# Rescheduling of a macaron MoE / SSM / MoE kernel: expert step order, split normalisation, tail order of the state-space block, and PE warm-up

A Trainium2 kernel in raw Bass, reviewed for correctness before it was run.

## The reference

~~~python
import numpy as np
import jax
import jax.numpy as jnp
def _softmax(x, axis=-1):
    return jax.nn.softmax(x, axis=axis)
def _gelu(x):
    return jax.nn.gelu(x, approximate=True)
def _silu(x):
    return jax.nn.silu(x)
def _sigmoid(x):
    return jax.nn.sigmoid(x)
def _layernorm(x, axis=-1, eps=1e-05):
    m = jnp.mean(x, axis=axis, keepdims=True)
    v = jnp.var(x, axis=axis, keepdims=True)
    return (x - m) / jnp.sqrt(v + eps)
def _scatter_add(tgt, idx, src, axis=0):
    return tgt.at[idx].add(src)
def _segment_sum(src, seg, n):
    return jax.ops.segment_sum(src, seg, n)
kernel_name = 'mk_macaron_d1_jaxref_r8_5de910'
def setup_inputs(seed: int=0):
    np.random.seed(seed)
    _w = jnp.asarray
    def _L0_attn_setup():
        import jax, jax.numpy as jnp
        import numpy as np
        BATCH, SEQ, D_MODEL, STATE_DIM = (8, 256, 128, 128)
        def _cayley_circulant_eigenvalues(a_params, n):
            half_n = n // 2
            a_full = jnp.zeros((n,), dtype=a_params.dtype)
            a_full = a_full.at[1:half_n].set(a_params[:half_n - 1])
            a_full = a_full.at[half_n + 1:].set(-a_params[:half_n - 1][::-1])
            omega = jnp.fft.fft(a_full).imag
            w2 = omega * omega
            denom = 1.0 + w2
            return ((1.0 - w2) / denom + 1j * (-2.0 * omega / denom)).astype(jnp.complex64)
        key = jax.random.key(seed)
        k1, k2, k3, k4 = jax.random.split(key, 4)
        u = jax.random.normal(k1, (BATCH, SEQ, D_MODEL), dtype=jnp.float32)
        a_params = jax.random.normal(k2, (STATE_DIM // 2,), dtype=jnp.float32) * 0.1
        B_w = jax.random.normal(k3, (STATE_DIM, D_MODEL), dtype=jnp.float32) / np.sqrt(D_MODEL).astype(np.float32)
        C_w = jax.random.normal(k4, (D_MODEL, STATE_DIM), dtype=jnp.float32) / np.sqrt(STATE_DIM).astype(np.float32)
        D = jnp.zeros((D_MODEL,), dtype=jnp.float32)
        return {'u': u, 'a_params': a_params, 'B_w': B_w, 'C_w': C_w, 'D': D}
    _L0_attn_in = _L0_attn_setup()
    def _L0_ffn_setup():
        import jax, jax.numpy as jnp
        import numpy as np
        B, S, D = (4, 256, 128)
        E = 8
        F = 512
        T = B * S
        CAP = 160
        key = jax.random.key(seed)
        k1, k2, k3, k4 = jax.random.split(key, 4)
        inputs = jax.random.normal(k1, (B, S, D), dtype=jnp.float32)
        gate_w = jax.random.normal(k2, (D, E), dtype=jnp.float32) / np.sqrt(D)
        w1 = jax.random.normal(k3, (E, D, F), dtype=jnp.float32) / np.sqrt(D)
        w2 = jax.random.normal(k4, (E, F, D), dtype=jnp.float32) / np.sqrt(F)
        return {'inputs': inputs, 'gate_w': gate_w, 'w1': w1, 'w2': w2}
    _L0_ffn_in = _L0_ffn_setup()
    _d = {'L0_attn_u': _L0_attn_in['u'], 'L0_attn_a_params': _L0_attn_in['a_params'], 'L0_attn_B_w': _L0_attn_in['B_w'], 'L0_attn_C_w': _L0_attn_in['C_w'], 'L0_attn_D': _L0_attn_in['D'], 'L0_ffn_gate_w': _L0_ffn_in['gate_w'], 'L0_ffn_w1': _L0_ffn_in['w1'], 'L0_ffn_w2': _L0_ffn_in['w2']}
    _x0 = _d['L0_attn_u']
    _d['L0_attn_u'] = jax.random.normal(jax.random.fold_in(jax.random.key(seed), 1), (8, 512, 128), dtype=_x0.dtype)
    del _x0
    return _d
def reference(L0_attn_u, L0_attn_a_params, L0_attn_B_w, L0_attn_C_w, L0_attn_D, L0_ffn_gate_w, L0_ffn_w1, L0_ffn_w2):
    def _L0_attn_ref(u, a_params, B_w, C_w, D):
        import jax, jax.numpy as jnp
        import numpy as np
        BATCH, SEQ, D_MODEL, STATE_DIM = (8, 256, 128, 128)
        def _cayley_circulant_eigenvalues(a_params, n):
            half_n = n // 2
            a_full = jnp.zeros((n,), dtype=a_params.dtype)
            a_full = a_full.at[1:half_n].set(a_params[:half_n - 1])
            a_full = a_full.at[half_n + 1:].set(-a_params[:half_n - 1][::-1])
            omega = jnp.fft.fft(a_full).imag
            w2 = omega * omega
            denom = 1.0 + w2
            return ((1.0 - w2) / denom + 1j * (-2.0 * omega / denom)).astype(jnp.complex64)
        n = B_w.shape[0]
        lambdas = _cayley_circulant_eigenvalues(a_params, n)
        Bu = jnp.einsum('bsd,nd->bsn', u, B_w)
        def step(h, bu_t):
            Wh = jnp.fft.ifft(lambdas * jnp.fft.fft(h.astype(jnp.float32))).real.astype(h.dtype)
            h_new = Wh + bu_t
            return (h_new, h_new)
        h0 = jnp.zeros((u.shape[0], n), dtype=u.dtype)
        _, hs = jax.lax.scan(step, h0, jnp.swapaxes(Bu, 0, 1))
        y = jnp.einsum('sbn,dn->bsd', hs, C_w) + D * u
        return y
    def _L0_ffn_ref(inputs, gate_w, w1, w2):
        import jax, jax.numpy as jnp
        import numpy as np
        B, S, D = (4, 256, 128)
        E = 8
        F = 512
        T = B * S
        CAP = 160
        tokens = inputs.reshape(-1, D)
        logits = tokens @ gate_w
        probs = jax.nn.softmax(logits, axis=-1)
        expert_idx = jnp.argmax(probs, axis=-1)
        mask1 = jax.nn.one_hot(expert_idx, E, dtype=tokens.dtype)
        pos = (jnp.cumsum(mask1, axis=0) - 1.0).astype(jnp.int32)
        sec_mask = mask1[:, :, None] * jax.nn.one_hot(pos, CAP, dtype=tokens.dtype)
        combine_weights = probs[:, :, None] * sec_mask
        expert_input = jnp.einsum('tec,td->ecd', sec_mask, tokens)
        h = jax.nn.relu(jnp.einsum('ecd,edf->ecf', expert_input, w1))
        expert_output = jnp.einsum('ecf,efd->ecd', h, w2)
        out = jnp.einsum('tec,ecd->td', combine_weights, expert_output)
        return out.reshape(inputs.shape)
    x = L0_attn_u
    x = x + 0.5 * _L0_ffn_ref(_layernorm(x, axis=-1), L0_ffn_gate_w, L0_ffn_w1, L0_ffn_w2)
    x = x + _L0_attn_ref(_layernorm(x, axis=-1), L0_attn_a_params, L0_attn_B_w, L0_attn_C_w, L0_attn_D)
    x = x + 0.5 * _L0_ffn_ref(_layernorm(x, axis=-1), L0_ffn_gate_w, L0_ffn_w1, L0_ffn_w2)
    return x
_drawn_inputs = setup_inputs
def setup_inputs(seed=0):
    import zlib
    import numpy as np
    out = dict(_drawn_inputs(seed))
    spreads = {'L0_attn_D': (0.0, 0.8)}
    factors = {}
    for name, (base, spread) in spreads.items():
        noise = np.random.default_rng([zlib.crc32(name.encode()), seed]).standard_normal(out[name].shape)
        drawn = base * np.exp(spread * noise) if base else spread * noise
        out[name] = jnp.asarray(drawn.astype(out[name].dtype))
    for name, factor in factors.items():
        out[name] = (out[name] * factor).astype(out[name].dtype)
    return out
~~~

## The kernel before

This version passed the check below.

Parts that the change does not touch are left out, as marked.

~~~python
import concourse.bass as bass
from concourse import mybir
from contextlib import ExitStack
def macaron_moe_ssm_kernel(nc, x_in, x_turned, a_params, b_w, c_w, c_w_turned, d_skip, gate_w, w1, w2,
                           const_center, const_early, const_late, out):
    F32, F16, BF16, I16, I32, U32 = (mybir.dt.float32, mybir.dt.float16, mybir.dt.bfloat16, mybir.dt.int16,
                                     mybir.dt.int32, mybir.dt.uint32)
    ALU, ACT, AX = mybir.AluOpType, mybir.ActivationFunctionType, mybir.AxisListType.X
    NB, SEQ, D = x_in.shape
    E, _, F = w1.shape
    P = 128
    T = NB * SEQ
    TB = SEQ // P
    NG = SEQ // TB
    PITCH = D + E
    NT = T // P
    CAP = 160
    SLOTS = E * CAP
    NS = SLOTS // P
    FC = F // P
    HC = FC // 2
    Q = 32
    SW = 64
    NSTRIP = SLOTS // SW
    PIECES = [[(0, NB)], [(0, NB // 2), (NB // 2, NB)]]
    LAST = NB - 1
    TURNED = [(0, 4), (4, NB)]
    HALF = NT // 2
    RANKS = [2, 6]
    SKIP = 2.0 * T
    EPS = 1e-5
    ctx = ExitStack()
    with ctx:
        def sb(name, shape, dt=F32):
            return ctx.enter_context(nc.sbuf_tensor(name, shape, dt))
        def sem(name):
            return ctx.enter_context(nc.semaphore(name))
        pair = [ctx.enter_context(nc.psum_tensor(f"pair{i}", [P, 1024], F32)) for i in range(4)]
# ... lines 39 to 71 left out
        xt = sb("xt", [P, T])
        x1 = sb("x1", [P, NT, D])
        x2 = sb("x2", [P, NT, D])
        xT = sb("xT", [P, 2, SEQ])
        lgT = sb("lgT", [P, 2, SEQ])
# ... lines 77 to 133 left out
        ssd = sb("ssd", [P, 4, TB])
        srs = sb("srs", [P, 2, TB])
        snb = sb("snb", [P, 2, TB])
        u = sb("u", [P, 2, TB, D])
        uT = sb("uT", [P, 2, SEQ])
# ... lines 139 to 146 left out
        x1_dram = nc.dram_tensor("x1_scratch", [T, D], F32, kind="Internal").ap()
# ... lines 148 to 163 left out
        gate_ps, gate_sb, omega_ps = sem("gate_ps"), sem("gate_sb"), sem("omega_ps")
        cg_ps, cg_sb, bh_ps, x0_sb, gh_ps, gg_sb = (sem(n) for n in ("cg_ps", "cg_sb", "bh_ps", "x0_sb", "gh_ps",
                                                                      "gg_sb"))
        xj_r, vt_ps, vt_sb, k_ps, k_sb, k0_sb, gate_parts, out_table, turns = (
            sem(n) for n in ("xj_r", "vt_ps", "vt_sb", "k_ps", "k_sb", "k0_sb", "gate_parts", "out_table", "turns"))
        logits = sem("logits")
        lgT_ps, lgT_sb = sem("lgT_ps"), sem("lgT_sb")
        def piece(n, k):
            return n * len(PIECES[0]) + k
        def hot_parts(n, k):
            t0, t1 = (b * TB for b in PIECES[n][k])
            return [(t0, (t0 + t1) // 2), ((t0 + t1) // 2, t1)]
        def parts_before(n, k):
            return sum(len(hot_parts(m, j)) for m in range(2) for j in range(len(PIECES[m])) if (m, j) < (n, k))
        marked, ranked, rank_read, hot, placed, indexed = (sem(n) for n in ("marked", "ranked", "rank_read", "hot",
                                                                            "placed", "indexed"))
        w1c_ps, w1c_sb = sem("w1c_ps"), sem("w1c_sb")
        rated, slotT_ps, slotT_sb, slot_logits = (sem(n) for n in ("rated", "slotT_ps", "slotT_sb", "slot_logits"))
        gsd_r, lg_r, pe_r = (sem(n) for n in ("gsd_r", "lg_r", "pe_r"))
        h_ps, h_sb, eo_ps, eo_sb, row_ps, row_sb = (sem(n) for n in ("h_ps", "h_sb", "eo_ps", "eo_sb", "row_ps",
                                                                     "row_sb"))
        svar, ssd_r, snb_r, u_r = (sem(n) for n in ("svar", "ssd_r", "snb_r", "u_r"))
        uT_ps, uT_sb, v_ps, vq_sb, va_r, vb_r, z_r = (sem(n) for n in ("uT_ps", "uT_sb", "v_ps", "vq_sb", "va_r",
                                                                       "vb_r", "z_r"))
        first_table, first_ps, u_half = sem("first_table"), sem("first_ps"), sem("u_half")
        zc_r, zs_r, state_r, lag_ps, y_ps, y_read, x2_r = (sem(n) for n in ("zc_r", "zs_r", "state_r", "lag_ps",
                                                                            "y_ps", "y_read", "x2_r"))
        def y_pair(b):
            return pair[b % 2][:, :].rearrange("p (h c) -> p h c", h=2)
        def y_of(b):
            return y_pair(b)[:, :, E:E + 2 * PITCH].rearrange("p h (r c) -> p h r c", c=PITCH)
        first = bank[5][:, 256:256 + 2 * TB * E].rearrange("p (k r e) -> p k r e", k=2, e=E)
        def experts_before(j):
            return -(-(j + 1) * P // CAP)
        def tiles_before(e):
            return -(-(e + 1) * CAP // P)
        def steps(text):
            return [(word[0], int(word[1])) for word in text.split()]
        pe_steps = steps("i0 x1 i1 x2 u0 i2 d0 i3 u1 i4 l0 l1 u2 i5 d1 i6 i7 l2 l3 l4 l5 u3 i8 i9 d2 l6 l7 l8 l9 "
                         "u4 o0 o1 d3 u5 o2 o3 d4 o4 u6 o5 d5 u7 o6 d6 o7 d7 o8 o9")
        dve_steps = steps("i0 i1 i2 i3 i4 d0 i5 i6 i7 i8 d1 i9 d2 l0 f0 o0 o1 d3 p5 "
                          "o2 o3 d4 p6 o4 o5 d5 o6 d6 o7 d7 o8 o9")
        act_steps = steps("i0 i1 u0 i2 i3 u1 i4 u2 i5 i6 i7 u3 i8 i9 g0 e0 u4 u5 u6 u7")
        block = ctx.enter_context(nc.Block())
        @block.sync
        def _(sp):
            sp.dma_start(center[:, :], const_center).then_inc(d_center, 16)
            for b in range(NB):
                sp.dma_start(xt[:, b * SEQ:(b + 1) * SEQ], x_turned[:, b * SEQ:(b + 1) * SEQ]).then_inc(d_xt[b], 16)
            sp.dma_start(bw[:, :], b_w).then_inc(d_bw, 16)
            sp.dma_start(cw[:, :], c_w).then_inc(d_cw, 16)
            sp.dma_start(cwT[:, 0:D], c_w_turned).then_inc(d_cwT, 16)
            sp.dma_start(cl[:, :], const_late).then_inc(d_late, 16)
            for i in range(2):
                h = slice(i * E // 2, (i + 1) * E // 2)
                sp.dma_start(w1s[:, h, :], w1[h].rearrange("e d f -> d e f")).then_inc(d_w1[i], 16)
                for e in range(i * E // 2, (i + 1) * E // 2):
                    sp.dma_start(w2s[:, e, :, :], w2[e].rearrange("(c p) d -> p c d", p=P)).then_inc(d_w2[i], 16)
            sp.dma_start(x1_dram, x_rows).then_inc(d_fill, 16)
            sp.wait_ge(d_fill, 16)
            sp.wait_ge(d_scatter, 16 * NS)
            for b in range(NB):
                sp.dma_start(x1[:, b * TB:(b + 1) * TB, :], tiles(x1_dram, b)).then_inc(d_x1[b], 16)
            for b in range(NB):
                sp.wait_ge(x2_r, b + 1)
                sp.dma_start(tiles(out_rows, b), x2[:, b * TB:(b + 1) * TB, :]).then_inc(d_out, 16)
            sp.wait_ge(d_out, 16 * NB)
            sp.wait_ge(d_scatter, 16 * NS * 2)
        @block.gpsimd
        def _(pool):
            links = [0]
            def link(ins):
                links[0] += 1
                ins.then_inc(pool_chain, 1)
                pool.wait_ge(pool_chain, links[0])
            nc.gpsimd.memset(eps[:, :], EPS).then_inc(eps_set, 1)
            for n in range(2):
                for mask in restart[n]:
                    link(nc.gpsimd.memset(mask[:, :, :], 1.0))
                    nc.gpsimd.memset(mask[:, :, 0:1], 0.0)
            pool.wait_ge(d_early, 16)
            nc.gpsimd.tensor_copy(rev_bf[:, :], rev)
            nc.gpsimd.tensor_copy(before_bf[:, :], before_p)
            nc.gpsimd.tensor_copy(after_bf[:, :], after_p)
            nc.gpsimd.tensor_copy(ident_bf[:, :], ident).then_inc(pool_set, 1)
            nc.gpsimd.tensor_copy(strip_no[:, :, :], iota_strip.unsqueeze(2).broadcast_to([P, NSTRIP, NT]))
            nc.gpsimd.tensor_copy(token_half[:, :], token_code).then_inc(pool_set, 1)
            nc.gpsimd.memset(xg[:, :, :], 0.0).then_inc(pool_set, 1)
            pool.wait_ge(gate_sb, 1)
            nc.gpsimd.tensor_copy(eye_gate[:, 0:D], ident)
            nc.gpsimd.tensor_copy(eye_gate[:, D:PITCH], gate_c[:, 0:E])
            nc.gpsimd.tensor_copy(tab[:, 0:E], gate_c[:, 0:E])
            nc.gpsimd.tensor_copy(tab0[:, PITCH:PITCH + E], gate_c[:, 0:E]).then_inc(gate_parts, 1)
            def gather(n):
                pool.wait_ge(indexed, n + 1)
                pool.wait_ge(pool_set, 3)
                if n == 1:
                    pool.wait_ge(d_out, 16 * NB)
                    pool.wait_ge(row_sb, NS)
                for j in range(NS):
                    pool.indirect_dma_start(xg[:, j, :], None, (x_rows, out_rows)[n],
                                            bass.IndirectOffsetOnAxis(ap=tok[:, j:j + 1], axis=0),
                                            bounds_check=T - 1, oob_is_err=False).then_inc(d_gather[j], 16)
            def scatter(n):
                if n == 0:
                    pool.wait_ge(d_fill, 16)
                for j in range(NS):
                    pool.wait_ge(row_sb, n * NS + j + 1)
                    pool.indirect_dma_start((x1_dram, out_rows)[n],
                                            bass.IndirectOffsetOnAxis(ap=tok[:, j:j + 1], axis=0),
                                            xnew[:, j, :], None,
                                            bounds_check=T - 1, oob_is_err=False).then_inc(d_scatter, 16)
            def first_tables():
                pool.wait_ge(k0_sb, 1)
                link(nc.gpsimd.memset(tg[:, :, :, :], 0.0))
                for k in range(TB):
                    nc.gpsimd.tensor_copy(tg[:, k, 0, k * E:].rearrange("p (j e) -> p j e", e=E),
                                          tab[:, E:E + PITCH * (TB - k)].rearrange("p (j c) -> p j c", c=PITCH)
                                          [:, :, D:PITCH])
                    ins = nc.gpsimd.tensor_copy(tg[:, k, 1, k * E:(k + 1) * E], gate_c[:, 0:E])
                ins.then_inc(first_table, 1)
            def turn_other_half(b):
                pool.wait_ge(vq_sb, b + 1)
                if b >= 1:
                    pool.wait_ge(z_r, b)
                nc.gpsimd.tensor_tensor(vb[:, :], vq[:, :], st[:, 0:NG], ALU.mult).then_inc(vb_r, 1)
            def turn_cosine(b):
                pool.wait_ge(z_r, b + 1)
                if b >= 1:
                    pool.wait_ge(state_r, b)
                nc.gpsimd.tensor_tensor(zc[:, :], z[:, 0:NG], ct[:, 0:NG], ALU.mult).then_inc(zc_r, 1)
            gather(0)
            scatter(0)
            first_tables()
            pool.wait_ge(turns, 1)
            for i in range(NB):
                turn_other_half(i)
# ... lines 301 to 304 left out
        def _(act):
# ... lines 306 to 321 left out
            act.wait_ge(gh_ps, 1)
            nc.scalar.copy(gg[:, :, :], bank[4][:, 0:2 * PITCH].rearrange("p (k c) -> p k c", k=2)).then_inc(gg_sb, 1)
            def copy_w1(e):
                act.wait_ge(w1c_ps, e + 1)
# ... lines 326 to 328 left out
            def slots(n):
# ... lines 330 to 341 left out
                for kind, i in act_steps:
# ... lines 343 to 347 left out
                        nc.scalar.activation(table_load[:, 1:2], eps[:, 0:1], ACT.Exp)
                    elif kind == "e":
                        act.wait_ge(lg_r, n + 1)
                        nc.scalar.activation(pe_[:, :, :], lg[:, :, :], ACT.Exp).then_inc(pe_r, 1)
                    else:
                        relu(i)
            slots(0)
            act.wait_ge(vt_ps, 1)
            nc.scalar.copy(vt[:, :, :], bank[5][:, :].rearrange("p (j f) -> p j f", j=TB)).then_inc(vt_sb, 1)
            act.wait_ge(k_ps, 1)
            nc.scalar.copy(tab[:, E + PITCH:E + 2 * PITCH], bank[4][:, PITCH:2 * PITCH])
            nc.scalar.copy(tab[:, E + 2 * PITCH:E + 4 * PITCH], bank[6][:, 0:2 * PITCH]).then_inc(k_sb, 1)
            def turned_part(b):
                act.wait_ge(v_ps, b + 1)
                if b >= 1:
                    act.wait_ge(vb_r, b)
                v = bank[5][:, 0:NG]
                nc.scalar.copy(vq[0:P // 2, :], v[P // 2:P, :])
                nc.scalar.copy(vq[P // 2:P, :], v[0:P // 2, :]).then_inc(vq_sb, 1)
            def copy_uT(b):
                act.wait_ge(uT_ps, b + 1)
                if b >= 2:
                    act.wait_ge(lag_ps, b - 1)
                nc.scalar.copy(uT[:, b % 2, :], bank[4][:, :]).then_inc(uT_sb, 1)
            def deviation(b):
                act.wait_ge(svar, b + 1)
                if b >= 4:
                    act.wait_ge(y_read, b - 3)
                nc.scalar.activation(ssd[:, b % 4, :], smv[:, b % 2, :, 1], ACT.Sqrt, bias=eps[:, 0:1]).then_inc(ssd_r, 1)
            def normalise(b):
                act.wait_ge(snb_r, b + 1)
                if b >= 2:
                    act.wait_ge(uT_ps, b - 1)
                for c in range(TB // 2 if b == 0 else TB):
                    ins = nc.scalar.activation(u[:, b % 2, c, :], x1[:, b * TB + c, :], ACT.Identity,
                                               bias=snb[:, b % 2, c:c + 1], scale=srs[:, b % 2, c:c + 1])
                ins.then_inc(u_r, 1)
            deviation(0)
            normalise(0)
            deviation(1)
            copy_uT(0)
            normalise(1)
            turned_part(0)
            for i in range(NB):
                if i + 1 < NB:
                    copy_uT(i + 1)
                if i + 2 < NB:
                    deviation(i + 2)
                if i + 1 < NB:
                    turned_part(i + 1)
                if i + 2 < NB:
                    normalise(i + 2)
            slots(1)
        @block.vector
        def _(dve):
            links = [0]
            def link(ins):
                links[0] += 1
                ins.then_inc(dve_chain, 1)
                dve.wait_ge(dve_chain, links[0])
            V = nc.vector
            V.memset(ones_bf[:, :], 1.0)
            V.memset(warm_in[:, :], 1.0).then_inc(warm_set, 1)
            link(V.memset(gate_c[:, :], 0.0))
            dve.wait_ge(gate_ps, 1)
            V.tensor_copy(gate_c[:, 0:E], bank[5][:, 0:E]).then_inc(gate_sb, 1)
            def powers(c, s, first, last):
# ... lines 415 to 453 left out
            def carried_table():
                dve.wait_ge(gg_sb, 1)
                for k in range(TB - 1):
                    back = TB - 1 - k
# ... lines 458 to 480 left out
            def mark(n, k, parts=(True, True)):
                b0, b1 = PIECES[n][k]
                if n == 0:
# ... lines 484 to 490 left out
                    link(ins)
                else:
                    wd = (b1 - b0) * TB
                    if parts[0]:
# ... lines 495 to 505 left out
            def number(n, k):
# ... lines 507 to 510 left out
                if n == 0:
                    dve.wait_ge(pool_set, 2)
                    dve.wait_ge(place_set, 1)
                rank = bank[RANKS[n]][:, 0:wd * E].rearrange("p (e t) -> p e t", e=E)
                V.tensor_tensor(own_count[:, :, ts], rank, chosen[n][k][:, :, :], ALU.mult).then_inc(rank_read, 1)
                dve.wait_ge(rank_read, piece(n, k) + 1)
                link(V.reduce_sum(count[:, ts], own_count[:, :, ts].rearrange("p e t -> p t e"), axis=AX))
# ... lines 518 to 538 left out
            def index(n):
# ... lines 540 to 547 left out
                for r in range(P // SW):
                    ins = V.scalar_tensor_tensor(tok[r * SW:(r + 1) * SW, :], tok_high[:, r::P // SW], float(HALF * P),
                                                 tok_low[:, r::P // SW], ALU.mult, ALU.add)
                ins.then_inc(indexed, 1)
            def slots(n):
                def slot_in(j):
# ... lines 554 to 565 left out
                def half_prob_end():
# ... lines 567 to 569 left out
                    link(V.scalar_tensor_tensor(gscale[:, :], grs[:, :], 0.5, prc[:, :], ALU.mult, ALU.mult))
                for kind, i in dve_steps:
                    if kind == "i":
                        slot_in(i)
# ... lines 574 to 580 left out
                    elif kind == "p":
                        if n == 0:
                            powers(ct, st, i, i + 1)
                            if i + 1 == NG.bit_length() - 1:
                                V.memset(z[:, 0:1], 0.0).then_inc(turns, 1)
                    else:
                        dve.wait_ge(row_ps, n * NS + i + 1)
                        V.scalar_tensor_tensor(xnew[:, i, :], bank[2 + i % 2][:, 0:P],
                                               gscale[:, i:i + 1], xg[:, i, :], ALU.mult, ALU.add).then_inc(row_sb, 1)
            V.memset(c1[:, 0:1], 1.0)
            V.memset(s1[:, 0:1], 0.0)
            eigenvalues()
            dve.wait_ge(pool_set, 1)
            mark(0, 0)
            number(0, 0)
            encode(0, 0)
            encode_place(0, 0)
            lagged_inputs()
            index(0)
            carried_table()
            powers(ct, st, 0, 5)
            slots(0)
            outward_tables()
            def stats(b):
                dve.wait_ge(d_x1[b], 16)
                for c in range(TB):
                    ins = V.bn_stats(sstat[:, b % 2, c, :], x1[:, b * TB + c, :])
                link(ins)
                if b >= 2:
                    dve.wait_ge(ssd_r, b - 1)
                for c in range(TB):
                    ins = V.bn_aggr(smv[:, b % 2, c, :], sstat[:, b % 2, c, :])
                ins.then_inc(svar, 1)
            def shift(b):
                dve.wait_ge(svar, b + 1)
                dve.wait_ge(ssd_r, b + 1)
                if b >= 2:
                    dve.wait_ge(u_r, b - 1)
                link(V.reciprocal(srs[:, b % 2, :], ssd[:, b % 4, :]))
                V.scalar_tensor_tensor(snb[:, b % 2, :], smv[:, b % 2, :, 0], -1.0, srs[:, b % 2, :],
                                       ALU.mult, ALU.mult).then_inc(snb_r, 1)
            halves = [(slice(P // 2, P), slice(0, P // 2)), (slice(0, P // 2), slice(P // 2, P))]
            def turn_back(b):
                dve.wait_ge(v_ps, b + 1)
                dve.wait_ge(vq_sb, b + 1)
                V.tensor_tensor(va[:, :], bank[5][:, 0:NG], ct[:, 0:NG], ALU.mult).then_inc(va_r, 1)
            def carry(b):
                dve.wait_ge(va_r, b + 1)
                dve.wait_ge(vb_r, b + 1)
                if b >= 1:
                    dve.wait_ge(zc_r, b)
                V.tensor_tensor_scan(z[:, 1:NG + 1], va[:, :], vb[:, :], 0.0, ALU.add, ALU.add).then_inc(z_r, 1)
                dve.wait_ge(z_r, b + 1)
                for src, dst in halves:
                    ins = V.tensor_tensor(zs[dst, :], z[src, 0:NG], st[src, 0:NG], ALU.mult)
                ins.then_inc(zs_r, 1)
            def turn_forth(b):
                dve.wait_ge(zs_r, b + 1)
                dve.wait_ge(zc_r, b + 1)
                if b >= 2:
                    dve.wait_ge(y_ps, b - 1)
                V.tensor_tensor(state[:, b % 2, :], zc[:, :], zs[:, :], ALU.add).then_inc(state_r, 1)
            def add_back(b):
                dve.wait_ge(y_ps, b + 1)
                V.tensor_tensor(x2[:, b * TB:(b + 1) * TB, :].rearrange("p (h r) d -> p h r d", h=2), y_of(b)[:, :, :, 0:D],
                                x1[:, b * TB:(b + 1) * TB, :].rearrange("p (h r) d -> p h r d", h=2),
                                ALU.add).then_inc(x2_r, 1)
            def gate_back(b):
                dve.wait_ge(y_ps, b + 1)
                part_of = lgu[:, :, :].rearrange("p (h r) e -> p h r e", h=2)
                sd = ssd[:, b % 4, :].rearrange("p (h r) -> p h r", h=2)
                for r, at_ in enumerate((0, E + 2 * PITCH)):
                    ins = V.tensor_tensor(part_of[:, :, r, :], y_pair(b)[:, :, at_:at_ + E],
                                          sd[:, :, r:r + 1].broadcast_to([P, 2, E]), ALU.mult)
                link(ins)
                V.tensor_tensor(lgs[:, b * TB:(b + 1) * TB, :].rearrange("p (h r) e -> p h r e", h=2),
                                y_of(b)[:, :, :, D:PITCH], part_of, ALU.add).then_inc(y_read, 1)
            def gate_first():
                dve.wait_ge(first_ps, 1)
                dve.wait_ge(y_read, LAST)
                link(V.tensor_tensor(lgu[:, :, :], first[:, 1, :, :],
                                     ssd[:, LAST % 4, :].unsqueeze(2).broadcast_to([P, TB, E]), ALU.mult))
                V.tensor_tensor(lgs[:, LAST * TB:NT, :], first[:, 0, :, :], lgu[:, :, :], ALU.add).then_inc(y_read, 1)
            def normalise_half():
                dve.wait_ge(snb_r, 1)
                for c in range(TB // 2, TB):
                    ins = V.tensor_scalar(u[:, 0, c, :], x1[:, c, :], srs[:, 0, c:c + 1], snb[:, 0, c:c + 1],
                                          ALU.mult, ALU.add)
                ins.then_inc(u_half, 1)
            stats(0)
            shift(0)
            normalise_half()
            stats(1)
            shift(1)
            for i in range(NB):
                turn_back(i)
                if i + 2 < NB:
                    stats(i + 2)
                carry(i)
                turn_forth(i)
                if i >= 1:
                    add_back(i - 1)
                    gate_back(i - 1)
                if i + 2 < NB:
                    shift(i + 2)
                if i == NB // 2:
                    mark(1, 0, (True, False))
                if i == NB // 2 + 1:
                    mark(1, 0, (False, True))
                if i == NB // 2 + 2:
                    number(1, 0)
                    encode(1, 0)
            gate_first()
            mark(1, 1)
            encode_place(1, 0)
            number(1, 1)
            encode(1, 1)
            encode_place(1, 1)
            add_back(LAST)
            index(1)
            slots(1)
        @block.tensor
        def _(pe):
            M = nc.tensor.matmul
            def keep_warm(n, to=4):
                for _ in range(n):
                    M(bank[to][:, :], ones_bf[:, :], warm_in[:, :], start=True, stop=True)
            pe.wait_ge(warm_set, 1)
            keep_warm(6)
            pe.wait_ge(d_center, 16)
            pe.wait_ge(d_gate, 16)
            M(bank[5][:, 0:E], center[:, :], gate[:, :], start=True, stop=True).then_inc(gate_ps, 1)
            keep_warm(2)
            pe.wait_ge(gate_sb, 1)
            def omega():
                pe.wait_ge(d_early, 16)
                pe.wait_ge(d_par, 16)
                M(bank[5][:, E:E + 1], sines[0:P // 2, :], par[:, :], start=True, stop=True).then_inc(omega_ps, 1)
            def gate_turned(k):
                for j, b in enumerate(range(*TURNED[k])):
                    if b == 1:
                        omega()
                    pe.wait_ge(d_xt[b], 16)
                    ins = M(bank[2 + k][j * Q:(j + 1) * Q, :], gate_c[:, :], xt[:, b * SEQ:(b + 1) * SEQ],
                            start=True, stop=True)
                ins.then_inc(lgT_ps, 1)
            def turn_logits(k):
                rows = (TURNED[k][1] - TURNED[k][0]) * Q
                pe.wait_ge(lgT_sb, k + 1)
                for c in range(TB):
                    ins = nc.tensor.transpose(bank[2 + k][:, c * rows:(c + 1) * rows],
                                              lgT[0:rows, k, :].rearrange("q (p c) -> q c p", c=TB)[:, c, :],
                                              ident[0:rows, 0:rows])
                ins.then_inc(logits, 1)
            def center_w1(e0, e1):
                for e in range(e0, e1):
# ... lines 737 to 740 left out
                    M(bank[e % 2][:, :], center[:, :], w1s[:, e, :], start=True, stop=True).then_inc(w1c_ps, 1)
            def rank(n, k):
                nb = PIECES[n][k][1] - PIECES[n][k][0]
                pe.wait_ge(marked, piece(n, k) + 1)
# ... lines 745 to 767 left out
            def slots(n):
                for kind, i in pe_steps:
                    if kind == "x":
                        keep_warm(i)
                    elif kind == "i":
                        pe.wait_ge(d_gather[i], 16 * (n + 1))
# ... lines 774 to 779 left out
                    elif kind == "l":
                        pe.wait_ge(slotT_sb, n * NS + i + 1)
                        pe.wait_ge(indexed, n + 1)
                        ins = M(bank[2][:, i * E:(i + 1) * E], xcT[:, i * P:(i + 1) * P], gate_c[:, 0:E],
                                start=True, stop=True)
# ... lines 785 to 797 left out
                    elif kind == "d":
                        if n == 0 and i % (E // 2) == 0:
                            pe.wait_ge(d_w2[i // (E // 2)], 16 * (E // 2))
                        pe.wait_ge(h_sb, n * 2 * E + 2 * i + 2)
                        if i >= 2:
                            pe.wait_ge(eo_sb, n * E + i - 1)
                        for c in range(FC):
                            ins = M(bank[6 + i % 2][:, 0:CAP], w2s[:, i, c, :], hT[:, i % 2, c, :],
                                    start=(c == 0), stop=(c == FC - 1))
                        ins.then_inc(eo_ps, 1)
                    else:
                        pe.wait_ge(eo_sb, n * E + min(E, experts_before(i)))
                        if i == 0:
                            pe.wait_ge(lg_r, n + 1)
                        if i >= 2:
                            pe.wait_ge(row_sb, n * NS + i - 1)
                        nc.tensor.transpose(bank[2 + i % 2][:, 0:P], eoT[:, i * P:(i + 1) * P], ident)\
                            .then_inc(row_ps, 1)
            gate_turned(0)
            turn_logits(0)
            gate_turned(1)
            turn_logits(1)
            pe.wait_ge(d_cw, 16)
            M(bank[4][:, 0:E], cw[:, :], gate_c[:, 0:E], start=True, stop=True).then_inc(cg_ps, 1)
            pe.wait_ge(d_late, 16)
            pe.wait_ge(d_bw, 16)
            M(bank[6][:, 0:D], basis_in[:, 0:P], bw[:, :], start=True, stop=True)
            M(bank[6][:, D:2 * D], basis_in[:, P:2 * P], bw[:, :], start=True, stop=True).then_inc(bh_ps, 1)
            pe.wait_ge(cg_sb, 1)
            pe.wait_ge(d_cwT, 16)
            M(bank[4][:, 0:PITCH], basis_out, cwT[:, :], start=True, stop=True)
            M(bank[4][:, PITCH:2 * PITCH], basis_turned, cwT[:, :], start=True, stop=True).then_inc(gh_ps, 1)
            pe.wait_ge(pool_set, 1)
            center_w1(0, 2)
            rank(0, 0)
            center_w1(2, E // 2)
            place(0, 0)
            center_w1(E // 2, E)
            keep_warm(4, 4)
            slots(0)
            pe.wait_ge(row_sb, NS)
            pe.wait_ge(xj_r, 1)
            pe.wait_ge(x0_sb, 1)
            pe.wait_ge(gg_sb, 1)
            for k in range(TB):
                ins = nc.tensor.transpose(bank[5][:, k * P:(k + 1) * P], xj[:, k, :], ident)
            ins.then_inc(vt_ps, 1)
            for k in range(TB):
                at_ = k % 2 * PITCH
                ins = M(bank[4 + 2 * (k // 2)][:, at_:at_ + PITCH], xj[:, k, :], gg[:, 0, :], start=True, stop=True)
            ins.then_inc(k_ps, 1)
            def turn_u(b):
                pe.wait_ge(u_r, b + 1)
                if b == 0:
                    pe.wait_ge(u_half, 1)
                if b >= 1:
                    pe.wait_ge(uT_sb, b)
                for c in range(TB):
                    ins = nc.tensor.transpose(bank[4][:, c * P:(c + 1) * P], u[:, b % 2, c, :], ident)
                ins.then_inc(uT_ps, 1)
            def group_sums(b):
                pe.wait_ge(uT_sb, b + 1)
                if b >= 1:
                    pe.wait_ge(va_r, b)
                for c in range(TB):
                    ins = M(bank[5][:, 0:NG], vt[:, TB - 1 - c, :],
                            uT[:, b % 2, c * P:(c + 1) * P], start=(c == 0), stop=(c == TB - 1))
                ins.then_inc(v_ps, 1)
            def within_pairs(b):
                if b >= 2:
                    pe.wait_ge(x2_r, b - 1)
                    pe.wait_ge(y_read, b - 1)
                y = y_pair(b)
                ut = [uT[:, b % 2, c * P:(c + 1) * P] for c in range(TB)]
                M(y[:, 0, 0:E + 2 * PITCH], ut[0], tab[:, 0:E + 2 * PITCH], start=True, stop=False,
                  skip_group_check=True)
                M(y[:, 1, E:E + 2 * PITCH], ut[0], tab[:, E + 2 * PITCH:E + 4 * PITCH], start=True, stop=False,
                  skip_group_check=True)
                M(y[:, 0, E + PITCH:2 * E + 2 * PITCH], ut[1], tab0[:, :], start=False, stop=False,
                  skip_group_check=True)
            def within_rest(b):
                y = y_pair(b)
                ut = [uT[:, b % 2, c * P:(c + 1) * P] for c in range(TB)]
                M(y[:, 1, E:E + 2 * PITCH], ut[1], tab[:, E + PITCH:E + 3 * PITCH], start=False, stop=False,
                  skip_group_check=True)
                M(y[:, 1, 0:E + 2 * PITCH], ut[2], tab[:, 0:E + 2 * PITCH], start=False, stop=False,
                  skip_group_check=True)
                M(y[:, 1, E + PITCH:2 * E + 2 * PITCH], ut[3], tab0[:, :], start=False, stop=False,
# ... lines 886 to 889 left out
                for h in range(2):
                    ins = M(y[:, h, E:E + 2 * PITCH], state[:, b % 2, :],
                            gt[:, 2 * h:2 * h + 2, :].rearrange("p r c -> p (r c)"), start=False, stop=True,
                            skip_group_check=True)
                ins.then_inc(y_ps, 1)
            def gates_within(b):
                pe.wait_ge(first_table, 1)
                pe.wait_ge(va_r, b + 1)
                for k in range(TB):
                    M(bank[5][:, 256:256 + 2 * TB * E], uT[:, b % 2, k * P:(k + 1) * P],
                      tg[:, k, :, :].rearrange("p k c -> p (k c)"), start=(k == 0), stop=False, skip_group_check=True)
            def gates_carried(b):
                pe.wait_ge(state_r, b + 1)
                M(first[:, 0, :, :], state[:, b % 2, :], gt[:, :, D:PITCH], start=False, stop=True,
                  skip_group_check=True).then_inc(first_ps, 1)
            keep_warm(16, 7)
            pe.wait_ge(d_x1[0], 16)
            keep_warm(14, 7)
            pe.wait_ge(vt_sb, 1)
            pe.wait_ge(k0_sb, 1)
            pe.wait_ge(out_table, 1)
            turn_u(0)
            for i in range(LAST):
                group_sums(i)
                if i >= 1:
                    read_out(i - 1)
                within_pairs(i)
                turn_u(i + 1)
                if i == NB // 2 + 2:
                    rank(1, 0)
                within_rest(i)
            group_sums(LAST)
            read_out(LAST - 1)
            gates_within(LAST)
            gates_carried(LAST)
            within_pairs(LAST)
            rank(1, 1)
            within_rest(LAST)
            read_out(LAST)
            place(1, 0)
            place(1, 1)
            keep_warm(14, 0)
            slots(1)
def shape_constants(np, P, E, SW, NSTRIP, NT):
    n = np.arange(P)
    eye = np.eye(P)
    k = np.arange(P) % (P // 2)
    rows = np.arange(1, P + 1)
    sines = -2.0 * np.sin(2 * np.pi * ((rows[:, None] * k[None, :]) % P) / P)
    sines[P // 2 - 1:, :] = 0.0
    TB = 4
    t = np.arange(NT)[None, :]
    low = ((t // TB) * P * TB + n[:, None] * TB + t % TB) % (NT * P // 2) + 1.0
    token_code = np.where(np.arange(NT)[None, :] < NT // 2, low, -low)
    early = np.concatenate([
        eye, sines,
        (n[:, None] < n[None, :]).astype(float), (n[:, None] > n[None, :]).astype(float),
        np.tile(E - np.arange(E), (P, 1)), np.tile(np.arange(SW), (P, 1)), np.tile(np.arange(NSTRIP), (P, 1)),
        token_code], axis=1)
    q = np.arange(P // 2)
    cos = np.cos(2 * np.pi * ((n[:, None] * q[None, :]) % P) / P)
    sin = np.sin(2 * np.pi * ((n[:, None] * q[None, :]) % P) / P)
    alt = (-1.0) ** n
    re_in, im_in = cos, -sin
    im_in[:, 0] = alt
    re_out, im_out = 2.0 / P * cos, -2.0 / P * sin
    re_out[:, 0], im_out[:, 0] = 1.0 / P, alt / P
    late = np.concatenate([re_in, im_in, im_in, -re_in, re_out, im_out, im_out, -re_out], axis=1)
    return (eye - 1.0 / P).astype(np.float32), early.astype(np.float32), late.astype(np.float32)
def kernel(**inputs):
    import numpy as np
    import concourse.bacc as bacc
    from concourse.bass_utils import run_bass_kernel_spmd
# ... lines 963 to 973 left out
    args = [nc.dram_tensor(n, a.shape, mybir.dt.from_np(a.dtype), kind="ExternalInput").ap()
            for n, a in arrays.items()]
    out = nc.dram_tensor("out", shape, mybir.dt.float32, kind="ExternalOutput").ap()
# ... lines 977 to 980 left out
~~~

## The change

The change shortens the critical path around the two expert passes and the state-space pass. Slot logits move earlier in the PE step list so that gating finishes sooner, and the Vector engine takes half of the normalisation of batch 1 as well as batch 0. At the end of the state-space pass, the residual add of the next-to-last batch is put off until the routing of the last piece has been encoded, and the last `rank` moves behind the last read-out. Additional warm-up matmuls keep the PE clock high before the first placement.

~~~diff
--- before.py
+++ after.py
@@ -198,11 +198,11 @@
         def tiles_before(e):
             return -(-(e + 1) * CAP // P)
         def steps(text):
             return [(word[0], int(word[1])) for word in text.split()]
-        pe_steps = steps("i0 x1 i1 x2 u0 i2 d0 i3 u1 i4 l0 l1 u2 i5 d1 i6 i7 l2 l3 l4 l5 u3 i8 i9 d2 l6 l7 l8 l9 "
+        pe_steps = steps("i0 x1 i1 x2 u0 i2 l0 l1 d0 i3 u1 i4 u2 i5 d1 i6 l2 l3 i7 l4 l5 u3 i8 l6 l7 i9 l8 l9 d2 "
                          "u4 o0 o1 d3 u5 o2 o3 d4 o4 u6 o5 d5 u7 o6 d6 o7 d7 o8 o9")
-        dve_steps = steps("i0 i1 i2 i3 i4 d0 i5 i6 i7 i8 d1 i9 d2 l0 f0 o0 o1 d3 p5 "
+        dve_steps = steps("i0 i1 i2 i3 i4 d0 i5 i6 i7 i8 d1 i9 l0 d2 f0 o0 o1 d3 p5 "
                           "o2 o3 d4 p6 o4 o5 d5 o6 d6 o7 d7 o8 o9")
         act_steps = steps("i0 i1 u0 i2 i3 u1 i4 u2 i5 i6 i7 u3 i8 i9 g0 e0 u4 u5 u6 u7")
         block = ctx.enter_context(nc.Block())
         @block.sync
@@ -254,13 +254,13 @@
             nc.gpsimd.tensor_copy(eye_gate[:, D:PITCH], gate_c[:, 0:E])
             nc.gpsimd.tensor_copy(tab[:, 0:E], gate_c[:, 0:E])
             nc.gpsimd.tensor_copy(tab0[:, PITCH:PITCH + E], gate_c[:, 0:E]).then_inc(gate_parts, 1)
             def gather(n):
-                pool.wait_ge(indexed, n + 1)
                 pool.wait_ge(pool_set, 3)
                 if n == 1:
+                    pool.wait_ge(row_sb, NS)
                     pool.wait_ge(d_out, 16 * NB)
-                    pool.wait_ge(row_sb, NS)
+                pool.wait_ge(indexed, n + 1)
                 for j in range(NS):
                     pool.indirect_dma_start(xg[:, j, :], None, (x_rows, out_rows)[n],
                                             bass.IndirectOffsetOnAxis(ap=tok[:, j:j + 1], axis=0),
                                             bounds_check=T - 1, oob_is_err=False).then_inc(d_gather[j], 16)
@@ -377,9 +377,9 @@
             def normalise(b):
                 act.wait_ge(snb_r, b + 1)
                 if b >= 2:
                     act.wait_ge(uT_ps, b - 1)
-                for c in range(TB // 2 if b == 0 else TB):
+                for c in range(TB // 2 if b < 2 else TB):
                     ins = nc.scalar.activation(u[:, b % 2, c, :], x1[:, b * TB + c, :], ACT.Identity,
                                                bias=snb[:, b % 2, c:c + 1], scale=srs[:, b % 2, c:c + 1])
                 ins.then_inc(u_r, 1)
             deviation(0)
@@ -615,8 +615,10 @@
                 dve.wait_ge(svar, b + 1)
                 dve.wait_ge(ssd_r, b + 1)
                 if b >= 2:
                     dve.wait_ge(u_r, b - 1)
+                if 2 <= b < 4:
+                    dve.wait_ge(u_half, b - 1)
                 link(V.reciprocal(srs[:, b % 2, :], ssd[:, b % 4, :]))
                 V.scalar_tensor_tensor(snb[:, b % 2, :], smv[:, b % 2, :, 0], -1.0, srs[:, b % 2, :],
                                        ALU.mult, ALU.mult).then_inc(snb_r, 1)
             halves = [(slice(P // 2, P), slice(0, P // 2)), (slice(0, P // 2), slice(P // 2, P))]
@@ -660,27 +662,29 @@
                 dve.wait_ge(y_read, LAST)
                 link(V.tensor_tensor(lgu[:, :, :], first[:, 1, :, :],
                                      ssd[:, LAST % 4, :].unsqueeze(2).broadcast_to([P, TB, E]), ALU.mult))
                 V.tensor_tensor(lgs[:, LAST * TB:NT, :], first[:, 0, :, :], lgu[:, :, :], ALU.add).then_inc(y_read, 1)
-            def normalise_half():
-                dve.wait_ge(snb_r, 1)
+            def normalise_half(b):
+                dve.wait_ge(snb_r, b + 1)
                 for c in range(TB // 2, TB):
-                    ins = V.tensor_scalar(u[:, 0, c, :], x1[:, c, :], srs[:, 0, c:c + 1], snb[:, 0, c:c + 1],
+                    ins = V.tensor_scalar(u[:, b, c, :], x1[:, b * TB + c, :], srs[:, b, c:c + 1], snb[:, b, c:c + 1],
                                           ALU.mult, ALU.add)
                 ins.then_inc(u_half, 1)
             stats(0)
             shift(0)
-            normalise_half()
+            normalise_half(0)
             stats(1)
             shift(1)
+            normalise_half(1)
             for i in range(NB):
                 turn_back(i)
                 if i + 2 < NB:
                     stats(i + 2)
                 carry(i)
                 turn_forth(i)
+                if 1 <= i < LAST:
+                    add_back(i - 1)
                 if i >= 1:
-                    add_back(i - 1)
                     gate_back(i - 1)
                 if i + 2 < NB:
                     shift(i + 2)
                 if i == NB // 2:
@@ -695,8 +699,9 @@
             encode_place(1, 0)
             number(1, 1)
             encode(1, 1)
             encode_place(1, 1)
+            add_back(LAST - 1)
             add_back(LAST)
             index(1)
             slots(1)
         @block.tensor
@@ -830,8 +835,10 @@
             pe.wait_ge(pool_set, 1)
             center_w1(0, 2)
             rank(0, 0)
             center_w1(2, E // 2)
+            pe.wait_ge(gg_sb, 1)
+            keep_warm(8, 4)
             place(0, 0)
             center_w1(E // 2, E)
             keep_warm(4, 4)
             slots(0)
@@ -847,10 +854,10 @@
                 ins = M(bank[4 + 2 * (k // 2)][:, at_:at_ + PITCH], xj[:, k, :], gg[:, 0, :], start=True, stop=True)
             ins.then_inc(k_ps, 1)
             def turn_u(b):
                 pe.wait_ge(u_r, b + 1)
-                if b == 0:
-                    pe.wait_ge(u_half, 1)
+                if b < 2:
+                    pe.wait_ge(u_half, b + 1)
                 if b >= 1:
                     pe.wait_ge(uT_sb, b)
                 for c in range(TB):
                     ins = nc.tensor.transpose(bank[4][:, c * P:(c + 1) * P], u[:, b % 2, c, :], ident)
@@ -919,14 +926,14 @@
                     rank(1, 0)
                 within_rest(i)
             group_sums(LAST)
             read_out(LAST - 1)
+            within_pairs(LAST)
             gates_within(LAST)
             gates_carried(LAST)
-            within_pairs(LAST)
-            rank(1, 1)
             within_rest(LAST)
             read_out(LAST)
+            rank(1, 1)
             place(1, 0)
             place(1, 1)
             keep_warm(14, 0)
             slots(1)
~~~

## The check

The check is the build for the chip, then a run in the instruction-level simulator with its race detector on. The run must end, and the outputs must be finite and agree with the reference within bounds. The ways it can end:

A. it passes
B. a data race: two accesses to the same memory (SBUF, PSUM or DRAM) that nothing orders, a PSUM bank conflict among them
C. a semaphore race: a wait that different increments can meet, or an increment or clear that is not ordered with a wait and can change what the wait sees
D. deadlock or hang: instructions wait on each other for ever, whether the build finds the cycle, the simulator stops, or the run times out
E. NaN or inf turns up in an output or on the way
F. wrong values: finite, but they differ from the reference by more than the check allows
G. a read of memory that was never written or still holds another tile's data, or an access out of bounds
H. the build refuses the kernel: no space, an operand or instruction that the hardware rules do not allow, or a check of the builder such as low-precision accumulation
I. the chip stops the program with an error

## The review, before the run

**Step lists.** The PE list now issues `l0 l1` before `d0`, and `l2`–`l9` before `d2`. Each `l` waits `slotT_sb >= n*NS+i+1`.
- `l1` needs slots 0–1, `l3` slot 3, `l5` slot 5, `l7` slot 7 and `l9` slot 9. The PE `i` step for each comes earlier in the list.
- The DVE and ACT lists reach those slots without needing a later PE step. DVE `d0` and `d1`, which precede `i5` and `i9`, are fed by PE `d0` and `d1`, both already issued.
- DVE now runs `l0` before `d2`, matching PE `l9` then `d2`. PE `d2` needs `eo_sb >= 1` and `d3` needs 2, so no cycle appears.

**Split normalisation.** ACT writes chunks 0–1 and DVE chunks 2–3 for b = 0 and 1.
- `u_half` reaches 2, and `turn_u(b)` waits `u_half >= b+1` for b < 2.
- `shift(2)` and `shift(3)` overwrite `srs` and `snb` after `u_r` and `u_half` reach 1 and 2.
- `normalise(2)` and `normalise(3)` overwrite `u` after `uT_ps`, which follows the transposes of both halves. Safe.

**Gather.** The same four waits appear in another order, and nothing before `index(1)` depends on the pool passing them. Safe.

**`keep_warm(8, 4)`.** It writes bank 4 after `pe.wait_ge(gg_sb, 1)`, so the ACT copy of `gg` has finished. That copy needs only `gh_ps`, issued earlier on PE. Safe.

**PE tail.**
- `within_pairs(7)` needs `x2_r >= 6` and `y_read >= 6`. `add_back(0..5)` and `gate_back(0..5)` supply both by i = 6.
- `gates_within` uses bank 5, so it does not clear the open groups in banks 2 and 3.
- `gate_first` needs `first_ps`, which now comes after `within_pairs(7)`. That has no dependency back on `gate_first`.
- `rank(1, 1)` waits for `mark(1, 1)`, which follows `gate_first`. No cycle.

**Deferred `add_back(LAST - 1)`.** This deserves the least trust. `y_pair(6)` is `pair[0]`, that is banks 0 and 1, assuming the omitted `bank` list halves the pairs in order. `add_back(6)` reads columns of both halves.

Before, it ran at i = 7 in the DVE loop, ahead of `gate_first`, `mark(1, 1)` and both late `encode_place` calls. PE reached `place(1, 1)` only after those encodes. So `keep_warm(14, 0)`, which writes all 512 columns of bank 0, came after the read through DVE order and the encode semaphore.

Now DVE runs `encode_place(1, 1)`, `add_back(LAST - 1)`, `add_back(LAST)`, `index(1)`. PE runs `place(1, 0)`, `place(1, 1)`, `keep_warm(14, 0)`. The last encode releases `place(1, 1)`, and PE can go straight on to overwrite bank 0. `keep_warm` contains no wait, and none stands before it. The next `x2_r` dependency is far downstream: SP output, `d_out`, gather, then `slots(1)`.

The timing is close. `add_back(6)` handles 512 fp32 elements per partition from PSUM, roughly 120+512 cycles at 0.96 GHz, or about 660 ns. The last placement part is a few short matmuls. PE may write bank 0 before or during the read. The Trainium skill's PSUM page calls for a semaphore guard per bank and quadrant between a TensorE write and a VectorE read, and says a collision also corrupts the read.

The `y_read` wait does not help: `gate_back(6)` still runs in the loop and says nothing about the later `add_back(6)`. `add_back(7)` uses banks 2 and 3, which `keep_warm` does not touch. `slots(1)` itself is safe through `indexed` and the gather.

A wait on `x2_r >= 7` inside the omitted body of `place` would close this. Placement for n = 0 sits between `center_w1` calls that use banks 0 and 1, so it probably lives in another bank. The old order also needed no such wait.

**Numerics.** The chunk arithmetic is the same `x*srs + snb` on another engine.

Chances: A 0.12, B 0.79, C 0.01, D 0.02, E 0.01, F 0.03, G 0.01, H 0.01, I 0.00.

Forecast: B

## The result

The version failed with a data race.

~~~text
PsumBankConflict: PSUM bank conflict (core 0): PE WRITE(pair0) and the earlier DVE READ(pair0) both use PSUM bank 0, partitions 0-31, and nothing orders them: the earlier instruction is DVE instruction #331 and engine PE is only synchronized with DVE instructions through #330. Two engines may not access one 2048-byte PSUM bank within the same 32-partition quadrant at the same time, reads included and whether or not their bytes overlap (here partitions 0-127 on DVE and 0-127 on PE): the bank is one single-ported RAM per partition and the hardware does not arbitrate. On trn2 the NEFF runs to completion and NRT reports TRAINIUM_NC_ERROR_TYPE_PSUM_COLLISION (NRT_EXEC_COMPLETED_WITH_ERR, code 1004), a colliding read can return corrupted data and a colliding Activation or DVE write is mostly dropped; measured for every pairing of a PE write, an Activation read or write and a DVE read or write in one block, clean across quadrants and across banks. Order the two with a semaphore wait, or put them on different banks. (neuron-cc's scheduler fences such pairs, in a pass concourse does not run; Tile serializes the accesses to each PSUM bank.)
Prior Instruction I-1242 : DVE TensorTensor wait:S[y_ps]>=7 out=[dt.float32@x2_set+3072:[[4096, 128], [1, 512]]] in=[dt.float32@pair0_set+8:[[1024, 128], [512, 2], [136, 2], [1, 128]], dt.float32@x1_set+3072:[[4096, 128], [1, 512]]] op=AluOpType.add  update:S[x2_r]++1
Current Instruction I-1943 :  PE Matmult out=[dt.float32@pair0_set:[[1024, 128], [1, 512]]] in=[dt.bfloat16@warm_in_set:[[512, 128], [1, 512]], dt.bfloat16@ones_bf_set:[[128, 128], [1, 128]]] start_tensor_calc=True stop_tensor_calc=True tile_size=(128, 128) tile_position=(0, 0) 
~~~

## The repair

A later version passed the same check. Against the failing version:

~~~diff
--- before.py
+++ after.py
@@ -929,19 +929,19 @@
             read_out(LAST - 1)
             within_pairs(LAST)
             gates_within(LAST)
             gates_carried(LAST)
             within_rest(LAST)
             read_out(LAST)
             rank(1, 1)
             place(1, 0)
             place(1, 1)
-            keep_warm(14, 0)
+            keep_warm(14, 4)
             slots(1)
 def shape_constants(np, P, E, SW, NSTRIP, NT):
     n = np.arange(P)
     eye = np.eye(P)
     k = np.arange(P) % (P // 2)
     rows = np.arange(1, P + 1)
     sines = -2.0 * np.sin(2 * np.pi * ((rows[:, None] * k[None, :]) % P) / P)
     sines[P // 2 - 1:, :] = 0.0
     TB = 4
~~~

## Why

**The two accesses.** The tool's earlier instruction is a DVE `TensorTensor` that waits `S[y_ps]>=7`, writes `x2_set+3072` and increments `x2_r`. In `add_back(b)` the wait is `y_ps >= b + 1`, so b = 6. The offset agrees: 6 batches × 4 chunks × 128 = 3072. This is the `add_back(LAST - 1)` that the change moved.

Its PSUM operand starts at `pair0_set+8` and steps by 512 and 136. It therefore reads both banks of `pair[0]`, and 256 of its 512 elements per partition lie in bank 0.

The later instruction is a PE matmul of `warm_in` and `ones_bf` into the first 512 of the 1024 columns of `pair0_set`, which is all of bank 0. After the state-space pass, `keep_warm(14, 0)` is the PE call of that form that names bank 0.

**Why nothing orders them.** Before the change, `add_back(6)` ran in the DVE loop at i = 7. That is ahead of `gate_first()`, `mark(1, 1)`, `number(1, 1)` and both late `encode_place` calls. Any PE wait satisfied by those later DVE instructions covered the read as well. `keep_warm(14, 0)` has no wait of its own and relied on this.

The change guards the loop call with `if 1 <= i < LAST:`, so at i = 7 it no longer runs. It puts `add_back(LAST - 1)` straight after `encode_place(1, 1)`. PE still runs `place(1, 1)` and then `keep_warm(14, 0)`.

The message puts the read at DVE #331 and PE's knowledge at #330, exactly one short. In DVE program order, the instruction before the moved read is the last one of `encode_place(1, 1)`. The wait that gives PE #330 is probably in `place(1, 1)`, but that body is left out.

PE's waits on this pair, in the code printed, do not cover the read:
- `within_pairs(7)` waits `x2_r >= 6`, which covers `add_back(0)` to `add_back(5)`. The moved call makes the seventh increment.
- It also waits `y_read >= 6`, which comes from `gate_back`, another reader of the pair.

**The repair.** One line changes: `keep_warm(14, 0)` becomes `keep_warm(14, 4)`. Bank 4 is not part of `pair[0]` or `pair[1]`, so the pending `add_back(6)` and `add_back(7)` do not touch it.

In the code printed (the bodies of `rank` and `place` are left out), the last earlier contents of bank 4 are the transposes of `turn_u(7)`, which ACT reads in `copy_uT(7)`. PE has already waited for that copy: `group_sums(LAST)` waits `uT_sb >= 8`. The warm-up write is therefore ordered behind the last reader.

PE's next real work, in `slots(1)`, begins with step `i0`, which waits `d_gather[0] >= 32`. `gather(1)` waits `d_out >= 16 * NB`, and SP issues the last output store only after `x2_r >= 8`. PE's work in `slots(1)` is thus behind both late residual adds.

This is a cure. The unordered use of bank 0 is gone, and the warm-up product is never needed. The deferred `add_back` stays where the change put it.

**Lines that have nothing to do with it.** The new step lists, the `gather` wait order, the split normalisation, `keep_warm(8, 4)` and the PE tail reorder all stand unchanged in the version that passed.

A wait `pe.wait_ge(x2_r, LAST)` before `keep_warm(14, 0)` would also order the pair, at the price of holding PE back (not run).

**Not settled.** The message reports missing order. It does not show that the two accesses overlapped in simulated time, nor that any output value was wrong.

## On a chip

Yes, it can do harm. The Trainium skill's PSUM page says a TensorE write that meets a VectorE read in one bank and quadrant ends the run with status 1004 and mostly corrupts the read. By the code, if the warm-up write merely lands before the read without overlapping it, batch 6 picks up warm-up sums of 128 × 1.0 × 1.0 = 128 in place of the bank-0 half of the state-space output that is added to `x1`; whether the timing on a chip brings either about is not shown.

## The review in hindsight

The review named the letter, the bank and both instructions. The deciding step was to ask what had ordered the old `add_back(6)` against `keep_warm(14, 0)`, and to find that it was only DVE program order ahead of the last encode.

It had noted that `within_pairs(7)` needs `x2_r >= 6`, saw that a wait on `x2_r >= 7` would order the pair, and ruled out `y_read` because `gate_back(6)` says nothing about the later `add_back(6)`. Its assumption that `pair[0]` is banks 0 and 1 is borne out by the message, which places `pair0` in bank 0 and shows a half step of 512.

The areas it called safe (step lists, split normalisation, gather order, first warm-up, PE tail) all stand in the version that passed. There is no real flaw to record.

## What to carry to other kernels

When a read of PSUM is moved later on its engine, look for every writer of that bank that was ordered only because the read used to precede some other signalled instruction. Warm-up or dummy matmuls count as writers: one that fills a whole bank needs the same ordering as real work. Count which increment the writer's waits actually reach. Where the result is thrown away, look for a bank whose last reader the engine has already waited for, and check also that it holds nothing still to be read and that no accumulation group is open in it.
